# Rescheduling one trip of the pipelined attention pass: PSUM ring order, PE, ScalarE and VectorE orders, K-stack copy moved to ScalarE, routing closed within its own trip

A Trainium2 kernel in raw Bass, reviewed for correctness before it was run.

## The reference

~~~python
import numpy as np
import jax
import jax.numpy as jnp
def _softmax(x, axis=-1):
    return jax.nn.softmax(x, axis=axis)
def _gelu(x):
    return jax.nn.gelu(x, approximate=True)
def _silu(x):
    return jax.nn.silu(x)
def _sigmoid(x):
    return jax.nn.sigmoid(x)
def _layernorm(x, axis=-1, eps=1e-05):
    m = jnp.mean(x, axis=axis, keepdims=True)
    v = jnp.var(x, axis=axis, keepdims=True)
    return (x - m) / jnp.sqrt(v + eps)
def _scatter_add(tgt, idx, src, axis=0):
    return tgt.at[idx].add(src)
def _segment_sum(src, seg, n):
    return jax.ops.segment_sum(src, seg, n)
kernel_name = 'mk_macaron_d1_jaxref_r8_d9d753'
def setup_inputs(seed: int=0):
    np.random.seed(seed)
    _w = jnp.asarray
    def _L0_attn_setup():
        import jax, jax.numpy as jnp
        import numpy as np
        B, S, D_IN, D_OUT, H = (2, 256, 128, 128, 16)
        HD = D_OUT // H
        key = jax.random.key(seed)
        ks = jax.random.split(key, 6)
        scale = 0.02
        return {'x': jax.random.normal(ks[0], (B, S, D_IN), dtype=jnp.float32), 'Wq': jax.random.normal(ks[1], (D_IN, D_OUT), dtype=jnp.float32) * scale, 'Wk': jax.random.normal(ks[2], (D_IN, D_OUT), dtype=jnp.float32) * scale, 'Wv': jax.random.normal(ks[3], (D_IN, D_OUT), dtype=jnp.float32) * scale, 'Wo': jax.random.normal(ks[4], (D_OUT, D_OUT), dtype=jnp.float32) * scale, 'bo': jax.random.normal(ks[5], (D_OUT,), dtype=jnp.float32) * scale}
    _L0_attn_in = _L0_attn_setup()
    def _L0_ffn_setup():
        import jax, jax.numpy as jnp
        import numpy as np
        import math
        B, T, D, H, E, TOPK, CAPF = (4, 256, 128, 16, 8, 2, 2.0)
        HD = D // H
        def layernorm(x, g, b, eps=1e-05):
            m = jnp.mean(x, -1, keepdims=True)
            v = jnp.mean(jnp.square(x - m), -1, keepdims=True)
            return (x - m) * jax.lax.rsqrt(v + eps) * g + b
        def block_forward(x, ln1_g, ln1_b, Wqkv, Wproj, ln2_g, ln2_b, Wgate, W1, b1, W2, b2):
            Bb, Tt, d = x.shape
            hd = HD
            half = hd // 2
            h = layernorm(x, ln1_g, ln1_b)
            qkv = (h @ Wqkv).reshape(Bb, Tt, H, 3 * hd)
            q, k, v = (qkv[..., :hd], qkv[..., hd:2 * hd], qkv[..., 2 * hd:])
            inv_freq = 1.0 / 10000.0 ** (jnp.arange(0, hd, 2, dtype=jnp.float32) / hd)
            ang = jnp.arange(Tt, dtype=jnp.float32)[:, None] * inv_freq
            sin = jnp.sin(ang)[None, :, None, :].astype(x.dtype)
            cos = jnp.cos(ang)[None, :, None, :].astype(x.dtype)
            def rope(t):
                t1, t2 = (t[..., :half], t[..., half:])
                return jnp.concatenate([t1 * cos - t2 * sin, t1 * sin + t2 * cos], -1)
            q, k = (rope(q), rope(k))
            scores = jnp.einsum('bqhd,bkhd->bhqk', q, k) / math.sqrt(hd)
            causal = jnp.tril(jnp.ones((Tt, Tt), dtype=bool))
            scores = jnp.where(causal, scores, jnp.asarray(-1000000000.0, scores.dtype))
            probs = jax.nn.softmax(scores, axis=-1)
            attn = jnp.einsum('bhqk,bkhd->bqhd', probs, v).reshape(Bb, Tt, d) @ Wproj
            x = x + attn
            h2 = layernorm(x, ln2_g, ln2_b)
            flat = h2.reshape(-1, d)
            N = flat.shape[0]
            capacity = int(math.ceil(CAPF * N / E))
            gates = jax.nn.softmax((flat @ Wgate).astype(jnp.float32), -1).astype(flat.dtype)
            _, top_inds = jax.lax.top_k(gates, TOPK)
            mask = jnp.zeros((N, E), dtype=bool).at[jnp.arange(N)[:, None], top_inds].set(True)
            pos = jnp.cumsum(mask.astype(jnp.int32), axis=0) * mask - 1
            keep = (pos < capacity) & mask
            t_flat = jnp.repeat(jnp.arange(N), TOPK)
            e_flat = top_inds.reshape(-1)
            p = pos[t_flat, e_flat]
            kp = keep[t_flat, e_flat]
            p_eff = jnp.where(kp, p, capacity)
            exp_in = jnp.zeros((E, capacity, d), flat.dtype).at[e_flat, p_eff].set(flat[t_flat], mode='drop')
            hmid = jax.nn.gelu(jnp.einsum('ecd,edf->ecf', exp_in, W1) + b1[:, None, :], approximate=False)
            exp_out = jnp.einsum('ecf,efd->ecd', hmid, W2) + b2[:, None, :]
            gate = gates[t_flat, e_flat] * kp.astype(flat.dtype)
            p_g = jnp.minimum(p_eff, capacity - 1)
            moe = jnp.zeros((N, d), flat.dtype).at[t_flat].add(exp_out[e_flat, p_g] * gate[:, None])
            return x + moe.reshape(Bb, Tt, d)
        key = jax.random.key(seed)
        ks = jax.random.split(key, 8)
        s = 0.02
        return {'x': jax.random.normal(ks[0], (B, T, D), jnp.float32), 'ln1_g': jnp.ones((D,), jnp.float32), 'ln1_b': jnp.zeros((D,), jnp.float32), 'Wqkv': jax.random.normal(ks[1], (D, 3 * D), jnp.float32) * s, 'Wproj': jax.random.normal(ks[2], (D, D), jnp.float32) * s, 'ln2_g': jnp.ones((D,), jnp.float32), 'ln2_b': jnp.zeros((D,), jnp.float32), 'Wgate': jax.random.normal(ks[3], (D, E), jnp.float32) * s, 'W1': jax.random.normal(ks[4], (E, D, 4 * D), jnp.float32) * s, 'b1': jnp.zeros((E, 4 * D), jnp.float32), 'W2': jax.random.normal(ks[5], (E, 4 * D, D), jnp.float32) * s, 'b2': jnp.zeros((E, D), jnp.float32)}
    _L0_ffn_in = _L0_ffn_setup()
    _d = {'L0_attn_x': _L0_attn_in['x'], 'L0_attn_Wq': _L0_attn_in['Wq'], 'L0_attn_Wk': _L0_attn_in['Wk'], 'L0_attn_Wv': _L0_attn_in['Wv'], 'L0_attn_Wo': _L0_attn_in['Wo'], 'L0_attn_bo': _L0_attn_in['bo'], 'L0_ffn_ln1_g': _L0_ffn_in['ln1_g'], 'L0_ffn_ln1_b': _L0_ffn_in['ln1_b'], 'L0_ffn_Wqkv': _L0_ffn_in['Wqkv'], 'L0_ffn_Wproj': _L0_ffn_in['Wproj'], 'L0_ffn_ln2_g': _L0_ffn_in['ln2_g'], 'L0_ffn_ln2_b': _L0_ffn_in['ln2_b'], 'L0_ffn_Wgate': _L0_ffn_in['Wgate'], 'L0_ffn_W1': _L0_ffn_in['W1'], 'L0_ffn_b1': _L0_ffn_in['b1'], 'L0_ffn_W2': _L0_ffn_in['W2'], 'L0_ffn_b2': _L0_ffn_in['b2']}
    _x0 = _d['L0_attn_x']
    _d['L0_attn_x'] = jax.random.normal(jax.random.fold_in(jax.random.key(seed), 1), (32, 256, 128), dtype=_x0.dtype)
    del _x0
    return _d
def reference(L0_attn_x, L0_attn_Wq, L0_attn_Wk, L0_attn_Wv, L0_attn_Wo, L0_attn_bo, L0_ffn_ln1_g, L0_ffn_ln1_b, L0_ffn_Wqkv, L0_ffn_Wproj, L0_ffn_ln2_g, L0_ffn_ln2_b, L0_ffn_Wgate, L0_ffn_W1, L0_ffn_b1, L0_ffn_W2, L0_ffn_b2):
    def _L0_attn_ref(x, Wq, Wk, Wv, Wo, bo):
        import jax, jax.numpy as jnp
        import numpy as np
        B, S, D_IN, D_OUT, H = (2, 256, 128, 128, 16)
        HD = D_OUT // H
        b, s, _ = x.shape
        q = (x @ Wq).reshape(b, s, H, HD).transpose(0, 2, 1, 3)
        k = (x @ Wk).reshape(b, s, H, HD).transpose(0, 2, 1, 3)
        v = (x @ Wv).reshape(b, s, H, HD).transpose(0, 2, 1, 3)
        scores = jnp.einsum('bhqd,bhkd->bhqk', q, k) / jnp.sqrt(jnp.float32(HD))
        causal = jnp.tril(jnp.ones((s, s), dtype=bool))
        scores = jnp.where(causal[None, None], scores, -jnp.inf)
        attn = jax.nn.softmax(scores, axis=-1)
        out = jnp.einsum('bhqk,bhkd->bhqd', attn, v)
        out = out.transpose(0, 2, 1, 3).reshape(b, s, D_OUT)
        return out @ Wo + bo
    def _L0_ffn_ref(x, ln1_g, ln1_b, Wqkv, Wproj, ln2_g, ln2_b, Wgate, W1, b1, W2, b2):
        import jax, jax.numpy as jnp
        import numpy as np
        import math
        B, T, D, H, E, TOPK, CAPF = (4, 256, 128, 16, 8, 2, 2.0)
        HD = D // H
        def layernorm(x, g, b, eps=1e-05):
            m = jnp.mean(x, -1, keepdims=True)
            v = jnp.mean(jnp.square(x - m), -1, keepdims=True)
            return (x - m) * jax.lax.rsqrt(v + eps) * g + b
        def block_forward(x, ln1_g, ln1_b, Wqkv, Wproj, ln2_g, ln2_b, Wgate, W1, b1, W2, b2):
            Bb, Tt, d = x.shape
            hd = HD
            half = hd // 2
            h = layernorm(x, ln1_g, ln1_b)
            qkv = (h @ Wqkv).reshape(Bb, Tt, H, 3 * hd)
            q, k, v = (qkv[..., :hd], qkv[..., hd:2 * hd], qkv[..., 2 * hd:])
            inv_freq = 1.0 / 10000.0 ** (jnp.arange(0, hd, 2, dtype=jnp.float32) / hd)
            ang = jnp.arange(Tt, dtype=jnp.float32)[:, None] * inv_freq
            sin = jnp.sin(ang)[None, :, None, :].astype(x.dtype)
            cos = jnp.cos(ang)[None, :, None, :].astype(x.dtype)
            def rope(t):
                t1, t2 = (t[..., :half], t[..., half:])
                return jnp.concatenate([t1 * cos - t2 * sin, t1 * sin + t2 * cos], -1)
            q, k = (rope(q), rope(k))
            scores = jnp.einsum('bqhd,bkhd->bhqk', q, k) / math.sqrt(hd)
            causal = jnp.tril(jnp.ones((Tt, Tt), dtype=bool))
            scores = jnp.where(causal, scores, jnp.asarray(-1000000000.0, scores.dtype))
            probs = jax.nn.softmax(scores, axis=-1)
            attn = jnp.einsum('bhqk,bkhd->bqhd', probs, v).reshape(Bb, Tt, d) @ Wproj
            x = x + attn
            h2 = layernorm(x, ln2_g, ln2_b)
            flat = h2.reshape(-1, d)
            N = flat.shape[0]
            capacity = int(math.ceil(CAPF * N / E))
            gates = jax.nn.softmax((flat @ Wgate).astype(jnp.float32), -1).astype(flat.dtype)
            _, top_inds = jax.lax.top_k(gates, TOPK)
            mask = jnp.zeros((N, E), dtype=bool).at[jnp.arange(N)[:, None], top_inds].set(True)
            pos = jnp.cumsum(mask.astype(jnp.int32), axis=0) * mask - 1
            keep = (pos < capacity) & mask
            t_flat = jnp.repeat(jnp.arange(N), TOPK)
            e_flat = top_inds.reshape(-1)
            p = pos[t_flat, e_flat]
            kp = keep[t_flat, e_flat]
            p_eff = jnp.where(kp, p, capacity)
            exp_in = jnp.zeros((E, capacity, d), flat.dtype).at[e_flat, p_eff].set(flat[t_flat], mode='drop')
            hmid = jax.nn.gelu(jnp.einsum('ecd,edf->ecf', exp_in, W1) + b1[:, None, :], approximate=False)
            exp_out = jnp.einsum('ecf,efd->ecd', hmid, W2) + b2[:, None, :]
            gate = gates[t_flat, e_flat] * kp.astype(flat.dtype)
            p_g = jnp.minimum(p_eff, capacity - 1)
            moe = jnp.zeros((N, d), flat.dtype).at[t_flat].add(exp_out[e_flat, p_g] * gate[:, None])
            return x + moe.reshape(Bb, Tt, d)
        return block_forward(x, ln1_g, ln1_b, Wqkv, Wproj, ln2_g, ln2_b, Wgate, W1, b1, W2, b2)
    x = L0_attn_x
    x = x + 0.5 * _L0_ffn_ref(_layernorm(x, axis=-1), L0_ffn_ln1_g, L0_ffn_ln1_b, L0_ffn_Wqkv, L0_ffn_Wproj, L0_ffn_ln2_g, L0_ffn_ln2_b, L0_ffn_Wgate, L0_ffn_W1, L0_ffn_b1, L0_ffn_W2, L0_ffn_b2)
    x = x + _L0_attn_ref(_layernorm(x, axis=-1), L0_attn_Wq, L0_attn_Wk, L0_attn_Wv, L0_attn_Wo, L0_attn_bo)
    x = x + 0.5 * _L0_ffn_ref(_layernorm(x, axis=-1), L0_ffn_ln1_g, L0_ffn_ln1_b, L0_ffn_Wqkv, L0_ffn_Wproj, L0_ffn_ln2_g, L0_ffn_ln2_b, L0_ffn_Wgate, L0_ffn_W1, L0_ffn_b1, L0_ffn_W2, L0_ffn_b2)
    return x
_drawn_inputs = setup_inputs
def setup_inputs(seed=0):
    import zlib
    import numpy as np
    out = dict(_drawn_inputs(seed))
    spreads = {'L0_ffn_ln1_g': (1.0, 0.6),
     'L0_ffn_ln1_b': (0.0, 0.8),
     'L0_ffn_ln2_g': (1.0, 0.6),
     'L0_ffn_ln2_b': (0.0, 0.8),
     'L0_ffn_b1': (0.0, 0.8),
     'L0_ffn_b2': (0.0, 0.632)}
    factors = {'L0_attn_Wq': 8.0,
     'L0_attn_Wk': 8.0,
     'L0_attn_Wv': 8.0,
     'L0_attn_Wo': 8.0,
     'L0_attn_bo': 3.612,
     'L0_ffn_Wqkv': 8.0,
     'L0_ffn_Wproj': 8.0,
     'L0_ffn_Wgate': 4.389,
     'L0_ffn_W1': 7.902,
     'L0_ffn_W2': 7.174}
    for name, (base, spread) in spreads.items():
        noise = np.random.default_rng([zlib.crc32(name.encode()), seed]).standard_normal(out[name].shape)
        drawn = base * np.exp(spread * noise) if base else spread * noise
        out[name] = jnp.asarray(drawn.astype(out[name].dtype))
    for name, factor in factors.items():
        out[name] = (out[name] * factor).astype(out[name].dtype)
    return out
~~~

## The kernel before

This version passed the check below.

Parts that the change does not touch are left out, as marked.

~~~python
from contextlib import ExitStack
import numpy as np
import concourse.bass as bass
from concourse import mybir
F32 = mybir.dt.float32
BF16 = mybir.dt.bfloat16
I32 = mybir.dt.int32
U32 = mybir.dt.uint32
ALU = mybir.AluOpType
ACT = mybir.ActivationFunctionType
AX = mybir.AxisListType
P = 128
D = 128
H = 16
HD = D // H
NB = 32
T = 2
S = T * P
N = NB * S
E = 8
TOPK = 2
CAP = (2 * N + E - 1) // E
F = 4 * D
FC = F // P
GROUP = 4 * P
EPS = 1e-5
SCALE = float(HD) ** -0.5
BIG = 1e30
JP = H // 2
NQK = 7 * HD
NMAX = 3
DROP = float(1 << 20)
RING = 3
RING_ORDER = [("S0", 1), ("ST0", 0), ("S1", 1), ("ST1", 0), ("S2", 1), ("ST2", 0), ("S3", 1), ("ST3", 0),
              ("PR", -1), ("S4", 1), ("ST4", 0), ("S5", 1), ("ST5", 0), ("QT", 2), ("KT", 2), ("MT", 1),
              ("QKV", 3), ("OT", 0)]
FIRST, LAST = -5, NB + 1
STEADY = (4, NB - 6)
S_UNITS = [(0, 0, 4), (1, 0, 2), (1, 2, 2), (0, 4, 4), (1, 4, 2), (1, 6, 2)]
ST_UNITS = [(0, 0, 2), (0, 2, 2), (1, 0, 4), (0, 4, 2), (0, 6, 2), (1, 4, 4)]
class Seq:
    def __init__(self, reg, const):
        self.reg, self.const, self.par = reg, const, const % 2
    def __add__(self, k):
        return Seq(self.reg, self.const + k)
    def live(self):
        return self.reg is not None or 0 <= self.const < NB
    def count(self, per, extra=0):
        fixed = per * self.const + extra
        return fixed if self.reg is None else self.reg * (2 * per) + fixed
    def of_parity(self, per):
        fixed = per * ((self.const - self.par) // 2 + 1)
        return fixed if self.reg is None else self.reg * per + fixed
def some(value):
    return not isinstance(value, int) or value > 0
def computed(eng, value):
    if not isinstance(value, int):
        eng.compute_val(value)
    return value
# ... lines 60 to 67 left out
def new_semaphore(nc, sems, name):
    sems.append(nc.alloc_semaphore(name=name))
# ... lines 70 to 73 left out
class Ring:
    def __init__(self):
        self.at, n = {}, 0
        self.per = len(RING_ORDER)
        assert self.per % RING == 0
        for b in range(FIRST, LAST + 1):
            for name, ahead in RING_ORDER:
                if 0 <= b + ahead < NB:
                    self.at[name, b + ahead] = n
                    n += 1
    def use(self, name, c):
        ref = c.const if c.reg is None else 8 + c.const
        n = self.at[name, ref]
# ... lines 87 to 91 left out
def attention_pass(nc, kind, r):
# ... lines 93 to 95 left out
    with ExitStack() as ctx:
        def sb(name, shape, dt=F32):
            return ctx.enter_context(nc.sbuf_tensor(f"{name}_{r.tag}", shape, dt))
        def sem(name):
            return new_semaphore(nc, sems, f"{name}_{r.tag}")
        psum = ctx.enter_context(nc.psum_tensor(f"psum_{r.tag}", [P, 8, 512], F32))
# ... lines 102 to 105 left out
        counts_ps = psum[:, 7, S + 2 * T * E:S + 2 * T * E + (T + 1) * E]
        def slot(n):
            return psum[:, 2 * n:2 * n + 2, :]
        z = sb("z", [P, 2, T, D])
# ... lines 110 to 114 left out
        QT = sb("QT", [P, 2, JP, S], BF16)
        KT = sb("KT", [P, 2, JP, S], BF16)
# ... lines 117 to 120 left out
        V = sb("V", [P, 2, T, H, 32])
        probs0 = sb("probs0", [P, H, S])
        probs1 = sb("probs1", [P, H, P])
        OT = sb("OT", [P, 4, S])
# ... lines 125 to 223 left out
        def _(sp):
# ... lines 225 to 231 left out
            for dst, src in loads:
                sp.dma_start(dst, src).then_inc(loaded, 16)
            def load(c):
                if some(due := computed(sp, (c + -2).of_parity(16))):
# ... lines 236 to 240 left out
            def place_max_rows(c):
# ... lines 242 to 244 left out
                for a in range(2):
                    for k in range(NMAX):
                        row, at = 64 * a + NQK + k, (a * NMAX + k) * JP
                        sp.dma_start(QT[row:row + 1, c.par, :, :],
                                     mT[at:at + JP, :]).then_inc(max_rows_in, 16)
            def body(b):
                if r.loads_x and (b + 6).live():
# ... lines 252 to 260 left out
        def _(pe):
            pe.wait_ge(loaded, 16 * n_loads)
            pe.wait_ge(consts_ready, 2)
            def transposed_values(c):
                pe.wait_ge(OT_ready, c.count(2, 2))
                n, uses = ring.use("OT", c)
                if some(uses):
                    pe.wait_ge(drained[n], uses)
                for t in range(T):
                    for s in range(4):
                        last = nc.tensor.transpose(slot(n)[:, t, s * P:(s + 1) * P],
                                                   OT[:, s, t * P:(t + 1) * P], r.identf[:])
                last.then_inc(filled[n], 1)
            def transpose_z(c):
                pe.wait_ge(z_ready, c.count(1, 1))
# ... lines 276 to 281 left out
                last.then_inc(zt_done, 1)
            def qkv(c):
                pe.wait_ge(hT_ready, c.count(1, 1))
                n, uses = ring.use("QKV", c)
                if some(uses):
                    pe.wait_ge(drained[n], uses)
                for t in range(T):
                    last = nc.tensor.matmul(slot(n)[:, t, 0:3 * D], hT[:, t * P:(t + 1) * P], wqkv[:],
                                            start=True, stop=True)
                last.then_inc(filled[n], 1)
            def maxima_unit(u, c):
                t, j0, nj = S_UNITS[u]
                if u == 0:
                    pe.wait_ge(QT_ready, c.count(1, 1))
                    pe.wait_ge(KT_ready, c.count(1, 1))
                n, uses = ring.use(f"S{u}", c)
                if some(uses):
                    pe.wait_ge(drained[n], uses)
                for a in range(2):
                    out = slot(n)[:, a, :].rearrange("p (j k) -> p j k", j=nj)
# ... lines 302 to 304 left out
                for j in range(nj):
                    for a in range(2):
                        out = slot(n)[:, a, :].rearrange("p (j k) -> p j k", j=nj)
                        last = nc.tensor.matmul(out[:, j, :], QT[rows[a], c.par, j0 + j, t * P:(t + 1) * P],
                                                KT[rows[a], c.par, j0 + j, 0:(t + 1) * P],
                                                start=False, stop=True, skip_group_check=True)
                last.then_inc(filled[n], 1)
            def scores_unit(u, c):
                t, j0, nj = ST_UNITS[u]
# ... lines 314 to 316 left out
                if some(uses):
                    pe.wait_ge(drained[n], uses)
                for a in range(2):
                    out = slot(n)[:, a, :].rearrange("p (j q) -> p j q", j=nj)
                    nc.tensor.matmul(out[:, :, 0:P], r.identb[:], r.later[:, None, :].to_broadcast([P, nj, P]),
                                     start=True, stop=False, skip_group_check=True)
                for j in range(nj):
                    for a in range(2):
                        out = slot(n)[:, a, :].rearrange("p (j q) -> p j q", j=nj)
                        last = nc.tensor.matmul(out[:, j, :], KT[rows_m[a], c.par, j0 + j, t * P:(t + 1) * P],
                                                QT[rows_m[a], c.par, j0 + j, t * P:S], start=False, stop=True,
                                                skip_group_check=True)
                last.then_inc(filled[n], 1)
            def values(half, s, c):
                if s == 0:
# ... lines 332 to 345 left out
            def transpose_attn(c):
                pe.wait_ge(attn_ready, c.count(1, 1))
                pe.wait_ge(hT_ready, c.count(1, 4) if c.reg is not None else min(c.const + 4, NB))
                if ffn and some(due := c.count(1)):
                    pe.wait_ge(counts_read, due)
# ... lines 351 to 354 left out
            def project(c):
                pe.wait_ge(attnT_ready, c.count(1, 1))
                n, uses = ring.use("PR", c)
                if some(uses):
                    pe.wait_ge(drained[n], uses)
                for t in range(T):
                    last = nc.tensor.matmul(slot(n)[:, 0, t * D:(t + 1) * D], attnT[:, t * P:(t + 1) * P],
                                            wout[:], start=True, stop=True)
                last.then_inc(filled[n], 1)
            def transpose_z2(c):
                pe.wait_ge(z2_ready, c.count(1, 1))
                pe.wait_ge(hT_ready, c.count(1, 5) if c.reg is not None else min(c.const + 5, NB))
                for t in range(T):
                    last = nc.tensor.transpose(z2_ps[:, t * P:(t + 1) * P], z2[:, c.par, t, :], r.identf[:])
                last.then_inc(z2t_done, 1)
            def router(c):
                pe.wait_ge(h2T_ready, c.count(1, 1))
                for t in range(T):
                    last = nc.tensor.matmul(logits_ps[:, t, :], h2T[:, t * P:(t + 1) * P],
                                            wgate[:], start=True, stop=True)
                last.then_inc(logits_done, 1)
            def counts(c):
                pe.wait_ge(chosen_ready, c.count(1, 1))
                out = counts_ps
# ... lines 379 to 384 left out
            def transpose_stack(name, side, c):
                if name == "QT":
                    pe.wait_ge(part3_ready, c.count(1, 1))
                n, uses = ring.use(name, c)
                if some(uses):
                    pe.wait_ge(drained[n], uses)
                out = slot(n).bitcast(BF16)
                for t in range(T):
                    for j in range(JP):
                        src = stack[:, c.par, side, t * H + 2 * j:t * H + 2 * j + 2, :, :]
                        last = nc.tensor.transpose(out[:, t, j * P:(j + 1) * P],
                                                   src.rearrange("p h s d -> p (h s d)"), r.identb[:])
                last.then_inc(filled[n], 1)
            def transpose_maxima(c):
                due = computed(pe, c.count(1, 1))
                n, uses = ring.use("MT", c)
                uses = computed(pe, uses)
                pe.wait_ge(consts_ready, 2)
                pe.wait_ge(m_ready, due)
                if some(uses):
                    pe.wait_ge(drained[n], uses)
                out = slot(n).bitcast(BF16)
                for t in range(T):
                    last = nc.tensor.transpose(out[0:2 * NMAX * JP, 0, t * P:(t + 1) * P],
                                               mparts[:, t].rearrange("p a k j -> p (a k j)"), r.identb[:])
                last.then_inc(filled[n], 1)
            def body(b):
                for u in range(6):
                    if (b + 1).live():
                        maxima_unit(u, b + 1)
                    if u == 0 and ffn and (b + -2).live():
                        counts(b + -2)
                    if u == 5 and (b + 3).live():
                        transpose_z(b + 3)
                    if b.live():
                        scores_unit(u, b)
                    if u == 2 and (b + -1).live():
                        transpose_attn(b + -1)
                    if u == 3 and (b + -1).live():
                        project(b + -1)
                    if u in (3, 4) and b.live():
                        values(0, u - 3, b)
                if (b + 2).live():
                    transpose_stack("QT", 0, b + 2)
                    transpose_stack("KT", 1, b + 2)
                if ffn and (b + -1).live():
                    transpose_z2(b + -1)
                if b.live():
                    values(1, 0, b)
                if (b + 1).live():
                    transpose_maxima(b + 1)
                if b.live():
                    values(1, 1, b)
                if ffn and (b + -1).live():
                    router(b + -1)
                if (b + 3).live():
                    qkv(b + 3)
                if b.live():
                    transposed_values(b)
            iterations(pe, body)
        @block.scalar
        def _(act):
            act.wait_ge(loaded, 16 * n_loads)
            act.wait_ge(consts_ready, 2)
            def copy_hT(c):
                act.wait_ge(zt_done, c.count(1, 1))
                if ffn:
                    nc.scalar.activation(hT[:], zt_ps, ACT.Identity, scale=g1[:], bias=b1[:]).then_inc(hT_ready, 1)
                else:
                    nc.scalar.activation(hT[:], zt_ps, ACT.Copy).then_inc(hT_ready, 1)
            def copy_qkv(c):
                n, uses = ring.use("QKV", c)
                act.wait_ge(filled[n], uses + 1)
                if some(due := c.count(1)):
                    act.wait_ge(rest_ready, due)
                if some(due := c.count(1, -1)):
                    act.wait_ge(V_ready, due)
                nc.scalar.activation(qk[:].rearrange("p k (t h) d -> p t k (h d)", t=T),
                                     slot(n)[:, :, 0:2 * D].rearrange("p t (k n) -> p t k n", k=2),
                                     ACT.Copy).then_inc(qk_copied, 1)
                nc.scalar.activation(vraw[:, c.par], slot(n)[:, :, 2 * D:3 * D], ACT.Copy).then_inc(drained[n], 1)
            def exponentials(u, c):
                t, j0, nj = ST_UNITS[u]
                n, uses = ring.use(f"ST{u}", c)
                act.wait_ge(filled[n], uses + 1)
                if some(due := c.count(2, -1 + u // 3)):
                    act.wait_ge(pv_done, due)
                dst = (probs0 if t == 0 else probs1)[:, 2 * j0:2 * (j0 + nj), :].rearrange("p (j a) q -> p a j q", a=2)
                nc.scalar.activation(dst, slot(n).rearrange("p a (j q) -> p a j q", j=nj), ACT.Exp,
                                     scale=SCALE).then_inc(probs_ready, 1)
                act.drain().then_inc(drained[n], 1)
            def first_part(c):
                act.wait_ge(rotated if ffn else qk_copied, c.count(1, 1))
                nc.scalar.activation(stack[:, c.par, 0, :, 0:3, :],
                                     qk[:, 0, :, None, :].to_broadcast([P, T * H, 3, HD]), ACT.Copy)
                nc.scalar.activation(stack[:, c.par, 1, :, 0:7:3, :],
                                     qk[:, 1, :, None, :].to_broadcast([P, T * H, 3, HD]),
                                     ACT.Copy).then_inc(part1_ready, 1)
            def second_part(c):
                act.wait_ge(rest_ready, c.count(1, 1))
                nc.scalar.activation(stack[:, c.par, 0, :, 3:6, :],
                                     residual[:, 0, :, None, :].to_broadcast([P, T * H, 3, HD]), ACT.Copy)
                nc.scalar.activation(stack[:, c.par, 1, :, 1:5:3, :],
                                     residual[:, 1, :, None, :].to_broadcast([P, T * H, 2, HD]),
                                     ACT.Copy).then_inc(part2_ready, 1)
            def copy_attnT(c):
                act.wait_ge(at_done, c.count(1, 1))
                if (c + -1).live():
                    k, uses = ring.use("PR", c + -1)
                    act.wait_ge(filled[k], uses + 1)
                nc.scalar.activation(attnT[:], at_ps, ACT.Copy).then_inc(attnT_ready, 1)
            def copy_values(half, c):
                act.wait_ge(pv_done, c.count(2, half + 1))
                if half == 0 and (c + -1).live():
                    k, uses = ring.use("OT", c + -1)
                    act.wait_ge(filled[k], uses + 1)
                nc.scalar.activation(OT[:, 2 * half:2 * half + 2, :].rearrange("p s q -> p (s q)"), o_bank,
                                     ACT.Copy).then_inc(OT_ready, 1)
            def copy_h2T(c):
                act.wait_ge(z2t_done, c.count(1, 1))
                if some(due := c.count(1)):
                    act.wait_ge(logits_done, due)
                nc.scalar.activation(h2T[:], z2_ps, ACT.Identity, scale=g2[:], bias=b2[:]).then_inc(h2T_ready, 1)
            def gate_exp(c):
                act.wait_ge(shift_ready, c.count(1, 1))
                nc.scalar.activation(gexp[:], lshift[:], ACT.Exp).then_inc(gexp_ready, 1)
            def copy_QT(c):
                n, uses = ring.use("QT", c)
                act.wait_ge(filled[n], uses + 1)
                nc.scalar.activation(QT[:, c.par].rearrange("p j (t q) -> p t j q", t=T),
                                     slot(n).bitcast(BF16).rearrange("p t (j q) -> p t j q", j=JP),
                                     ACT.Copy).then_inc(QT_ready, 1)
                act.drain().then_inc(drained[n], 1)
            def place_V(c):
                if some(due := c.count(2, -2)):
                    act.wait_ge(pv_done, due)
                nc.scalar.activation(V[:, c.par, :, :, 0:HD], vraw[:, c.par].rearrange("p t (h d) -> p t h d", d=HD),
                                     ACT.Copy).then_inc(V_ready, 1)
            def body(b):
                if b.live():
                    exponentials(0, b)
                    exponentials(1, b)
                if (b + 2).live():
                    first_part(b + 2)
                if b.live():
                    exponentials(2, b)
                if (b + -1).live():
                    copy_attnT(b + -1)
                if b.live():
                    exponentials(3, b)
                if (b + 2).live():
                    second_part(b + 2)
                if b.live():
                    copy_values(0, b)
                    exponentials(4, b)
                if (b + 3).live():
                    copy_hT(b + 3)
                if b.live():
                    exponentials(5, b)
                if (b + 2).live():
                    copy_QT(b + 2)
                if ffn and (b + -1).live():
                    copy_h2T(b + -1)
                if b.live():
                    copy_values(1, b)
                if (b + 3).live():
                    copy_qkv(b + 3)
                if ffn and (b + -1).live():
                    gate_exp(b + -1)
                if (b + 2).live():
                    place_V(b + 2)
            iterations(act, body)
        @block.vector
        def _(dve):
            for par in range(2):
                nc.vector.memset(stack[:, par], 0.0)
                nc.vector.memset(V[:, par], 0.0)
            if ffn:
                nc.vector.memset(carry[:], 0.0)
            dve.drain()
            for par in range(2):
                nc.vector.memset(stack[:, par, 1, :, 7, 0:NMAX], 1.0)
                last = nc.vector.memset(V[:, par, :, :, HD:HD + 1], 1.0)
            last.then_inc(consts_ready, 2)
            dve.wait_ge(loaded, 16 * n_loads)
            def tokens(buf, c, t):
                return buf[:, bass.ds(c.count(S, t * D), D)]
            def ln_stats(k, src):
                for t in range(T):
                    nc.vector.bn_stats(stats[:, k, t, :], src(t))
# ... lines 575 to 578 left out
                nc.vector.tensor_scalar(var_eps[:, k, :], mv[:, k, :, 1], EPS, None,
                                        ALU.add).then_inc(var_ready[k], 1)
            def ln_apply(k, c, dst, src):
                dve.wait_ge(rstd_ready[k], c.count(1, 1))
                mean_of = 0 if k == 1 else k
                for t in range(T):
                    last = nc.vector.tensor_scalar(dst(t), src(t), mv[:, mean_of, t, 0:1], rstd[:, k, t:t + 1],
                                                   ALU.subtract, ALU.mult)
                return last
            def combine(c):
                dve.wait_ge(gathered[c.par], c.of_parity(16 * T * TOPK))
                for k in range(TOPK):
                    for t in range(T):
                        n = t * TOPK + k
                        nc.vector.scalar_tensor_tensor(moe[:, t, :], eo[:, c.par, n, :],
                                                       r.gate[:, bass.ds(c.count(T * TOPK, n), 1)],
                                                       tokens(r.Y, c, t) if k == 0 else moe[:, t, :],
                                                       ALU.mult, ALU.add)
                    dve.drain()
# ... lines 598 to 602 left out
            def norm_values(c):
                dve.drain()
                n, uses = ring.use("OT", c)
                dve.wait_ge(filled[n], uses + 1)
                src = slot(n).rearrange("p t (h r) -> p t h r", r=32)
                nc.vector.reciprocal(rden[:], src[:, :, :, HD])
# ... lines 609 to 614 left out
                last.then_inc(attn_ready, 1)
                dve.drain().then_inc(drained[n], 1)
            def maxima(u, c):
                t, j0, nj = S_UNITS[u]
                n, uses = ring.use(f"S{u}", c)
                dve.wait_ge(filled[n], uses + 1)
                dst = nmax[:, t * H:(t + 1) * H].rearrange("p (j a) -> p a j", a=2)[:, :, j0:j0 + nj]
                nc.vector.tensor_reduce(dst, slot(n).rearrange("p a (j k) -> p a j k", j=nj), AX.X, ALU.max,
                                        negate=True).then_inc(drained[n], 1)
            def maxima_parts(c):
                m = [mparts[:, :, :, k, :] for k in range(NMAX)]
                whole = nmax[:].rearrange("p (t j a) -> p t a j", t=T, a=2)
# ... lines 627 to 638 left out
                                        qk[:].rearrange("p k h d -> p (k h) d"),
                                        stack[:, c.par].rearrange("p k h s d -> p (k h) s d")[:, :, 0, :],
                                        ALU.subtract).then_inc(rest_ready, 1)
            def third_part(c):
                dve.wait_ge(part2_ready, c.count(1, 1))
                nc.vector.tensor_tensor(stack[:, c.par, 0, :, 6, :], residual[:, 0],
                                        stack[:, c.par, 0, :, 4, :], ALU.subtract)
                nc.vector.tensor_tensor(stack[:, c.par, 1, :, 2:6:3, :],
                                        residual[:, 1, :, None, :].to_broadcast([P, T * H, 2, HD]),
                                        stack[:, c.par, 1, :, 4:5, :].to_broadcast([P, T * H, 2, HD]),
                                        ALU.subtract).then_inc(part3_ready, 1)
            def copy_mT(c):
                n, uses = ring.use("MT", c)
                dve.wait_ge(filled[n], uses + 1)
                if some(due := c.count(96)):
                    dve.wait_ge(max_rows_in, due)
                nc.vector.tensor_copy(mT[:], slot(n).bitcast(BF16)[0:2 * NMAX * JP, 0, 0:S]).then_inc(mT_ready, 1)
                dve.drain().then_inc(drained[n], 1)
            def copy_KT(c):
                n, uses = ring.use("KT", c)
                dve.wait_ge(filled[n], uses + 1)
                nc.vector.tensor_copy(KT[:, c.par].rearrange("p j (t q) -> p t j q", t=T),
                                      slot(n).bitcast(BF16).rearrange("p t (j q) -> p t j q", j=JP)
                                      ).then_inc(KT_ready, 1)
                dve.drain().then_inc(drained[n], 1)
            def residual_sum(c):
                n, uses = ring.use("PR", c)
                dve.wait_ge(filled[n], uses + 1)
                out = r.Y if ffn else r.X
                for t in range(T):
                    last = nc.vector.tensor_tensor(tokens(out, c, t), tokens(out, c, t),
                                                   slot(n)[:, 0, t * D:(t + 1) * D], ALU.add)
                last.then_inc(drained[n], 1)
                dve.drain()
                if not ffn:
                    for t in range(T):
                        nc.vector.tensor_tensor(tokens(out, c, t), tokens(out, c, t), bias[:], ALU.add)
            def route_shift(c):
                dve.wait_ge(logits_done, c.count(1, 1))
                nc.vector.tensor_reduce(nlmax[:], logits_ps, AX.X, ALU.max, negate=True)
                dve.drain()
                nc.vector.tensor_tensor(lshift[:], logits_ps, nlmax[:, :, None].to_broadcast([P, T, E]),
                                        ALU.add).then_inc(shift_ready, 1)
                dve.drain().then_inc(logits_read, 1)
            def route_choose(c):
                dve.wait_ge(gexp_ready, c.count(1, 1))
                nc.vector.tensor_reduce(gsum[:], gexp[:], AX.X, ALU.add)
# ... lines 686 to 708 left out
                nc.vector.tensor_tensor(chosen[:], onehot[:, :, 0, :], onehot[:, :, 1, :],
                                        ALU.add).then_inc(chosen_ready, 1)
            def route_queue(c):
                dve.wait_ge(counts_done, c.count(1, 1))
                nc.vector.tensor_tensor(count[:], counts_ps[:, 0:T * E].rearrange("p (t e) -> p t e", e=E),
                                        carry[:, None, :].to_broadcast([P, T, E]), ALU.add)
                dve.drain()
                nc.vector.tensor_tensor(carry[:], counts_ps[:, T * E:(T + 1) * E], carry[:],
                                        ALU.add).then_inc(counts_read, 1)
                nc.vector.tensor_tensor(picked[:], onehot[:],
                                        count[:, :, None, :].to_broadcast([P, T, TOPK, E]), ALU.mult)
                dve.drain()
                if some(due := computed(dve, c.count(1))):
                    dve.wait_ge(consts_ready, 2)
                    dve.wait_ge(placed, due)
                nc.vector.tensor_reduce(pos[:].rearrange("p (t k) -> p t k", t=T), picked[:], AX.X,
                                        ALU.add).then_inc(pos_ready, 1)
            def body(b):
                if (b + -1).live():
                    norm_values(b + -1)
                if (b + 1).live():
                    maxima(0, b + 1)
                    maxima(1, b + 1)
                if ffn and (b + -2).live():
                    route_queue(b + -2)
                if (b + 1).live():
                    maxima(2, b + 1)
                if (b + 2).live():
                    rest(b + 2)
                if (b + 1).live():
                    maxima(3, b + 1)
                if (b + -1).live():
                    residual_sum(b + -1)
                    if ffn:
                        ln_stats(2, lambda t: tokens(r.Y, b + -1, t))
                if (b + 1).live():
                    maxima(4, b + 1)
                if (b + 2).live():
                    third_part(b + 2)
                if ffn and (b + 4).live():
                    dve.drain()
                    if r.loads_x:
                        dve.wait_ge(x_loaded[(b + 4).par], (b + 4).of_parity(16))
                    ln_stats(0, lambda t: tokens(r.X, b + 4, t))
                if (b + 1).live():
                    maxima(5, b + 1)
                if ffn and (b + -1).live():
                    if some(due := (b + -3).of_parity(16 * T * TOPK)):
                        dve.wait_ge(sent[(b + -1).par], due)
                    ln_apply(2, b + -1, lambda t: z2[:, (b + -1).par, t, :],
                             lambda t: tokens(r.Y, b + -1, t)).then_inc(z2_ready, 1)
                if (b + 1).live():
                    maxima_parts(b + 1)
                if (b + 2).live():
                    copy_KT(b + 2)
                if (b + 1).live():
                    copy_mT(b + 1)
                if not ffn and (b + 4).live():
                    combine(b + 4)
                    ln_stats(0, lambda t: tokens(r.X, b + 4, t))
                if ffn and (b + -1).live():
                    route_shift(b + -1)
                    route_choose(b + -1)
                if (b + 4).live():
                    if some(due := (b + 4).count(1, -1)):
                        dve.wait_ge(zt_done, due)
                    if ffn:
                        ln_apply(0, b + 4, lambda t: tokens(r.Y, b + 4, t), lambda t: tokens(r.X, b + 4, t))
                    ln_apply(1 if ffn else 0, b + 4, lambda t: z[:, (b + 4).par, t, :],
                             lambda t: tokens(r.X, b + 4, t)).then_inc(z_ready, 1)
            iterations(dve, body)
        @block.gpsimd
        def _(pool):
            pool.sem_inc(begun, 1)
            last_slot = pool.to_reg(E * CAP - 1)
            def root(k, c):
                pool.wait_ge(var_ready[k], c.count(1, 1))
                nc.gpsimd.tensor_tensor(rstd[:, k, :], var_eps[:, k, :], r.minus_half[:, 0:T],
                                        ALU.pow).then_inc(rstd_ready[k], 1)
            def root_again(c):
                first, second, v = rstd[:, 0, :], rstd[:, 1, :], again[:]
                pool.drain()
                nc.gpsimd.tensor_tensor(v, mv[:, 0, :, 1], first, ALU.mult)
                pool.drain()
                nc.gpsimd.tensor_tensor(v, v, first, ALU.mult)
                pool.drain()
                nc.gpsimd.tensor_scalar(v, v, EPS, None, ALU.add)
                pool.drain()
                nc.gpsimd.tensor_tensor(v, v, r.minus_half[:, 0:T], ALU.pow)
# ... lines 798 to 820 left out
            def route_place(c):
# ... lines 822 to 836 left out
                if some(due := computed(pool, (c + -2).of_parity(16 * T * TOPK))):
                    pool.wait_ge(begun, 1)
                    pool.wait_ge(sent[c.par], due)
                nc.gpsimd.tensor_copy(send_to[:, c.par, :], send_f[:]).then_inc(send_ready, 1)
            def send(c):
# ... lines 842 to 844 left out
                for t in range(T):
                    for k in range(TOPK):
                        n = t * TOPK + k
                        nc.gpsimd.indirect_dma_start(
                            out=r.expert_in, out_offset=bass.IndirectOffsetOnAxis(send_to[:, c.par, n:n + 1], 0),
                            in_=z2[:, c.par, t, :], in_offset=None, bounds_check=last_slot,
                            oob_is_err=False).then_inc(sent[c.par], 16)
            def gather(c):
                if some(due := computed(pool, c.count(1, -1))):
# ... lines 854 to 883 left out
            if ffn:
                for par in range(2):
                    pool.wait_ge(sent[par], 16 * T * TOPK * NB // 2)
    give_back(nc, sems)
def expert_pass(nc, r):
# ... lines 889 to 892 left out
    with ExitStack() as ctx:
        def sb(name, shape, dt=F32):
            return ctx.enter_context(nc.sbuf_tensor(f"{name}_{r.tag}", shape, dt))
        def sem(name):
            return new_semaphore(nc, sems, f"{name}_{r.tag}")
        psum = ctx.enter_context(nc.psum_tensor(f"psum_{r.tag}", [P, 8, 512], F32))
# ... lines 899 to 928 left out
        class Group:
            def __init__(self, reg, const):
                self.reg, self.const, self.par = reg, const, const % 2
            def count(self, per, extra=0):
                fixed = per * self.const + extra
                return fixed if self.reg is None else self.reg * (groups * per) + fixed
            def of_parity(self, per):
                fixed = per * ((self.const - self.par) // 2 + 1)
                return fixed if self.reg is None else self.reg * (groups // 2 * per) + fixed
# ... lines 938 to 1003 left out
        def _(pe):
            def transpose_in(g):
                pe.wait_ge(rows_in[g.par], g.of_parity(16))
                if some(due := g.count(1)):
                    pe.wait_ge(xT_ready, due)
# ... lines 1009 to 1104 left out
def last_pass(nc, r):
    sems = []
    with ExitStack() as ctx:
        def sb(name, shape, dt=F32):
            return ctx.enter_context(nc.sbuf_tensor(f"{name}_{r.tag}", shape, dt))
        def sem(name):
            return new_semaphore(nc, sems, f"{name}_{r.tag}")
        K = T * TOPK
# ... lines 1113 to 1150 left out
        def _(dve):
            def tokens(buf, c, t):
                return buf[:, bass.ds(c.count(S, t * D), D)]
            def combine(c):
                dve.wait_ge(gathered[c.par], c.of_parity(16 * K))
                if some(due := (c + -2).of_parity(16)):
                    dve.wait_ge(stored[c.par], due)
# ... lines 1158 to 1188 left out
def macaron(nc, inp, out):
# ... lines 1190 to 1200 left out
    r.expert_in = nc.dram_tensor("expert_in", [E * CAP, D], F32, kind="Internal").ap()
    r.expert_out = nc.dram_tensor("expert_out", [E * CAP, D], F32, kind="Internal").ap()
    with ExitStack() as ctx:
        def sb(name, shape, dt=F32):
            return ctx.enter_context(nc.sbuf_tensor(name, shape, dt))
# ... lines 1206 to 1219 left out
        made, zeroed = (nc.alloc_semaphore(name=n) for n in ("made", "zeroed"))
# ... lines 1221 to 1273 left out
def kernel(**inputs):
# ... lines 1275 to 1278 left out
    aps = {k: nc.dram_tensor(f"in_{k}", v.shape, mybir.dt.from_np(v.dtype), kind="ExternalInput").ap()
           for k, v in arrays.items()}
    out = nc.dram_tensor("out", (NB, S, D), F32, kind="ExternalOutput").ap()
# ... lines 1282 to 1285 left out
~~~

## The change

The change reorders one trip of the software-pipelined attention pass so that the chain from attention output through projection, second layer norm, router and expert counts finishes within one trip instead of spilling into the next. The attention transpose and projection move one unit earlier. The z and z2 transposes go between score units and the router behind the last one, and `counts` and `route_queue` now serve `b + -1` at the end of the trip. The copy of the transposed K stack moves from VectorE to ScalarE through a shared `copy_stack`, and `RING_ORDER` is rewritten to match the new order in which PE fills the three PSUM slots.

~~~diff
--- before.py
+++ after.py
@@ -30,11 +30,11 @@
 NQK = 7 * HD
 NMAX = 3
 DROP = float(1 << 20)
 RING = 3
-RING_ORDER = [("S0", 1), ("ST0", 0), ("S1", 1), ("ST1", 0), ("S2", 1), ("ST2", 0), ("S3", 1), ("ST3", 0),
-              ("PR", -1), ("S4", 1), ("ST4", 0), ("S5", 1), ("ST5", 0), ("QT", 2), ("KT", 2), ("MT", 1),
-              ("QKV", 3), ("OT", 0)]
+RING_ORDER = [("S0", 1), ("ST0", 0), ("S1", 1), ("ST1", 0), ("S2", 1), ("ST2", 0), ("PR", -1), ("S3", 1),
+              ("ST3", 0), ("S4", 1), ("ST4", 0), ("S5", 1), ("ST5", 0), ("QKV", 3), ("QT", 2), ("KT", 2),
+              ("MT", 1), ("OT", 0)]
 FIRST, LAST = -5, NB + 1
 STEADY = (4, NB - 6)
 S_UNITS = [(0, 0, 4), (1, 0, 2), (1, 2, 2), (0, 4, 4), (1, 4, 2), (1, 6, 2)]
 ST_UNITS = [(0, 0, 2), (0, 2, 2), (1, 0, 4), (0, 4, 2), (0, 6, 2), (1, 4, 4)]
@@ -411,35 +411,35 @@
             def body(b):
                 for u in range(6):
                     if (b + 1).live():
                         maxima_unit(u, b + 1)
-                    if u == 0 and ffn and (b + -2).live():
-                        counts(b + -2)
-                    if u == 5 and (b + 3).live():
-                        transpose_z(b + 3)
                     if b.live():
                         scores_unit(u, b)
+                    if u == 1 and (b + -1).live():
+                        transpose_attn(b + -1)
                     if u == 2 and (b + -1).live():
-                        transpose_attn(b + -1)
-                    if u == 3 and (b + -1).live():
                         project(b + -1)
                     if u in (3, 4) and b.live():
                         values(0, u - 3, b)
+                    if u == 3 and (b + 3).live():
+                        transpose_z(b + 3)
+                    if u == 4 and ffn and (b + -1).live():
+                        transpose_z2(b + -1)
+                    if u == 5 and ffn and (b + -1).live():
+                        router(b + -1)
+                if (b + 3).live():
+                    qkv(b + 3)
                 if (b + 2).live():
                     transpose_stack("QT", 0, b + 2)
                     transpose_stack("KT", 1, b + 2)
-                if ffn and (b + -1).live():
-                    transpose_z2(b + -1)
                 if b.live():
                     values(1, 0, b)
                 if (b + 1).live():
                     transpose_maxima(b + 1)
                 if b.live():
                     values(1, 1, b)
                 if ffn and (b + -1).live():
-                    router(b + -1)
-                if (b + 3).live():
-                    qkv(b + 3)
+                    counts(b + -1)
                 if b.live():
                     transposed_values(b)
             iterations(pe, body)
         @block.scalar
@@ -507,14 +507,14 @@
                 nc.scalar.activation(h2T[:], z2_ps, ACT.Identity, scale=g2[:], bias=b2[:]).then_inc(h2T_ready, 1)
             def gate_exp(c):
                 act.wait_ge(shift_ready, c.count(1, 1))
                 nc.scalar.activation(gexp[:], lshift[:], ACT.Exp).then_inc(gexp_ready, 1)
-            def copy_QT(c):
-                n, uses = ring.use("QT", c)
+            def copy_stack(name, dst, done, c):
+                n, uses = ring.use(name, c)
                 act.wait_ge(filled[n], uses + 1)
-                nc.scalar.activation(QT[:, c.par].rearrange("p j (t q) -> p t j q", t=T),
+                nc.scalar.activation(dst.rearrange("p j (t q) -> p t j q", t=T),
                                      slot(n).bitcast(BF16).rearrange("p t (j q) -> p t j q", j=JP),
-                                     ACT.Copy).then_inc(QT_ready, 1)
+                                     ACT.Copy).then_inc(done, 1)
                 act.drain().then_inc(drained[n], 1)
             def place_V(c):
                 if some(due := c.count(2, -2)):
                     act.wait_ge(pv_done, due)
@@ -523,35 +523,35 @@
             def body(b):
                 if b.live():
                     exponentials(0, b)
                     exponentials(1, b)
+                if (b + -1).live():
+                    copy_attnT(b + -1)
                 if (b + 2).live():
                     first_part(b + 2)
                 if b.live():
                     exponentials(2, b)
-                if (b + -1).live():
-                    copy_attnT(b + -1)
-                if b.live():
                     exponentials(3, b)
                 if (b + 2).live():
                     second_part(b + 2)
-                if b.live():
-                    copy_values(0, b)
-                    exponentials(4, b)
                 if (b + 3).live():
                     copy_hT(b + 3)
                 if b.live():
-                    exponentials(5, b)
-                if (b + 2).live():
-                    copy_QT(b + 2)
+                    exponentials(4, b)
+                    copy_values(0, b)
                 if ffn and (b + -1).live():
                     copy_h2T(b + -1)
                 if b.live():
-                    copy_values(1, b)
+                    exponentials(5, b)
                 if (b + 3).live():
                     copy_qkv(b + 3)
                 if ffn and (b + -1).live():
                     gate_exp(b + -1)
+                if (b + 2).live():
+                    copy_stack("QT", QT[:, (b + 2).par], QT_ready, b + 2)
+                    copy_stack("KT", KT[:, (b + 2).par], KT_ready, b + 2)
+                if b.live():
+                    copy_values(1, b)
                 if (b + 2).live():
                     place_V(b + 2)
             iterations(act, body)
         @block.vector
@@ -653,15 +653,8 @@
                 if some(due := c.count(96)):
                     dve.wait_ge(max_rows_in, due)
                 nc.vector.tensor_copy(mT[:], slot(n).bitcast(BF16)[0:2 * NMAX * JP, 0, 0:S]).then_inc(mT_ready, 1)
                 dve.drain().then_inc(drained[n], 1)
-            def copy_KT(c):
-                n, uses = ring.use("KT", c)
-                dve.wait_ge(filled[n], uses + 1)
-                nc.vector.tensor_copy(KT[:, c.par].rearrange("p j (t q) -> p t j q", t=T),
-                                      slot(n).bitcast(BF16).rearrange("p t (j q) -> p t j q", j=JP)
-                                      ).then_inc(KT_ready, 1)
-                dve.drain().then_inc(drained[n], 1)
             def residual_sum(c):
                 n, uses = ring.use("PR", c)
                 dve.wait_ge(filled[n], uses + 1)
                 out = r.Y if ffn else r.X
@@ -726,57 +719,52 @@
             def body(b):
                 if (b + -1).live():
                     norm_values(b + -1)
                 if (b + 1).live():
-                    maxima(0, b + 1)
-                    maxima(1, b + 1)
-                if ffn and (b + -2).live():
-                    route_queue(b + -2)
-                if (b + 1).live():
-                    maxima(2, b + 1)
+                    for u in range(3):
+                        maxima(u, b + 1)
                 if (b + 2).live():
                     rest(b + 2)
-                if (b + 1).live():
-                    maxima(3, b + 1)
                 if (b + -1).live():
                     residual_sum(b + -1)
                     if ffn:
                         ln_stats(2, lambda t: tokens(r.Y, b + -1, t))
                 if (b + 1).live():
+                    maxima(3, b + 1)
                     maxima(4, b + 1)
+                if ffn and (b + -1).live():
+                    if some(due := (b + -3).of_parity(16 * T * TOPK)):
+                        dve.wait_ge(sent[(b + -1).par], due)
+                    ln_apply(2, b + -1, lambda t: z2[:, (b + -1).par, t, :],
+                             lambda t: tokens(r.Y, b + -1, t)).then_inc(z2_ready, 1)
                 if (b + 2).live():
                     third_part(b + 2)
-                if ffn and (b + 4).live():
+                if (b + 1).live():
+                    maxima(5, b + 1)
+                if ffn and (b + -1).live():
+                    route_shift(b + -1)
+                if (b + 4).live():
+                    if not ffn:
+                        combine(b + 4)
                     dve.drain()
                     if r.loads_x:
                         dve.wait_ge(x_loaded[(b + 4).par], (b + 4).of_parity(16))
                     ln_stats(0, lambda t: tokens(r.X, b + 4, t))
                 if (b + 1).live():
-                    maxima(5, b + 1)
+                    maxima_parts(b + 1)
                 if ffn and (b + -1).live():
-                    if some(due := (b + -3).of_parity(16 * T * TOPK)):
-                        dve.wait_ge(sent[(b + -1).par], due)
-                    ln_apply(2, b + -1, lambda t: z2[:, (b + -1).par, t, :],
-                             lambda t: tokens(r.Y, b + -1, t)).then_inc(z2_ready, 1)
-                if (b + 1).live():
-                    maxima_parts(b + 1)
-                if (b + 2).live():
-                    copy_KT(b + 2)
+                    route_choose(b + -1)
                 if (b + 1).live():
                     copy_mT(b + 1)
-                if not ffn and (b + 4).live():
-                    combine(b + 4)
-                    ln_stats(0, lambda t: tokens(r.X, b + 4, t))
-                if ffn and (b + -1).live():
-                    route_shift(b + -1)
-                    route_choose(b + -1)
                 if (b + 4).live():
                     if some(due := (b + 4).count(1, -1)):
                         dve.wait_ge(zt_done, due)
                     if ffn:
                         ln_apply(0, b + 4, lambda t: tokens(r.Y, b + 4, t), lambda t: tokens(r.X, b + 4, t))
                     ln_apply(1 if ffn else 0, b + 4, lambda t: z[:, (b + 4).par, t, :],
                              lambda t: tokens(r.X, b + 4, t)).then_inc(z_ready, 1)
+                if ffn and (b + -1).live():
+                    route_queue(b + -1)
             iterations(dve, body)
         @block.gpsimd
         def _(pool):
             pool.sem_inc(begun, 1)
~~~

## The check

The check is the build for the chip, then a run in the instruction-level simulator with its race detector on. The run must end, and the outputs must be finite and agree with the reference within bounds. The ways it can end:

A. it passes
B. a data race: two accesses to the same memory (SBUF, PSUM or DRAM) that nothing orders, a PSUM bank conflict among them
C. a semaphore race: a wait that different increments can meet, or an increment or clear that is not ordered with a wait and can change what the wait sees
D. deadlock or hang: instructions wait on each other for ever, whether the build finds the cycle, the simulator stops, or the run times out
E. NaN or inf turns up in an output or on the way
F. wrong values: finite, but they differ from the reference by more than the check allows
G. a read of memory that was never written or still holds another tile's data, or an access out of bounds
H. the build refuses the kernel: no space, an operand or instruction that the hardware rules do not allow, or a check of the builder such as low-precision accumulation
I. the chip stops the program with an error

## The review, before the run

**Ring slots (banks 0-5).** PE now fills S0 ST0 S1 ST1 S2 ST2 PR S3 ST3 S4 ST4 S5 ST5 QKV QT KT MT OT. This is the new `RING_ORDER` entry for entry, still 18 long and divisible by `RING`. Entry k waits for the drain of entry k-3:
- S4 waits for PR (`residual_sum`, now before `maxima(3)`).
- QKV waits for ST4, QT for S5, KT for ST5.
- MT waits for QKV, OT for QT.
- The next trip's S0 waits for KT, ST0 for MT and S1 for OT.

Each of these drains comes early enough in its engine's order. The short trips were also traced. At b=-1, S2(0) waits for KT(0), which ScalarE drained at b=-2. At b=31, ST5 waits for PR(30). At b=30, MT(31) waits for ST4.

**Bank 7.** The Trainium skill's PSUM page says two engines on one bank and quadrant collide even at different addresses, so every pair needs an order. The old PE cycle was at(c), z(c+4), z2(c), router(c), counts(c), with counts in the next trip. The new cycle is identical; counts just falls at the end of the same trip.
- at to z: `project` waits for `attnT_ready`.
- z to z2: `hT_ready, c.count(1, 5)`, which is b+4.
- z2 to router: `h2T_ready`.
- router to counts: `chosen_ready`, which VectorE raises after its drained logits reads.
- counts(b-1) to at(b): `counts_read` >= b, raised after the drain behind the first read.

Without a live z2, `qkv` waits for `hT_ready` before the next z.

**Bank 6.** Moving `copy_values(0, b)` behind `exponentials(4, b)` is safe. PE issues `values(0, 1, b)` after ST4 in any case, and the second half still needs `OT_ready`.

**KT and QT.** `copy_stack(b + 2)` overwrites the parity that `scores_unit(5, b)` reads. Its `filled` wait covers a transpose issued after ST5(b), so PE order protects both buffers. The `max_rows_in` wait for trip b also precedes it.

**Deadlock, steady trip.** ScalarE's `copy_hT` needs z at u=3, which needs ST2, S2, the previous trip's `z_ready` and this trip's `copy_attnT`, which stands earlier on ScalarE. `copy_h2T` needs z2 at u=4, and so `ln_apply(2)`, behind `maxima(4)`. The router follows ST5 on PE and needs `copy_h2T`, which precedes ScalarE's ST5. `gate_exp` needs `route_shift`, which stands after `maxima(5)`. `counts` needs `route_choose`, and `route_queue` needs `counts`. No edge runs backwards.

**Routing buffers.** `route_queue(b-1)` needs `placed` >= b-1, so `route_place(b-2)`, whose `pos_ready` came from the previous trip. `chosen` is rewritten only after the previous `route_queue` saw `counts_done`. `carry`, `count` and `onehot` keep their order and drains. With `LAST = NB + 1`, routing of 31 ends at b=32, and Pool still has b=33 to send it.

**VectorE hazards.** Without ffn, `combine` is followed by `dve.drain()` before `ln_stats(0)`. `maxima_parts` directly followed `maxima(5)` in the old non-ffn pass, so its own synchronisation must suffice. `residual` goes to `third_part` through `rest_ready` and `part2_ready`. The `x_loaded` wait is now reachable without ffn, but SP's own load is also gated by `r.loads_x` alone, so the flag must be false there.

**V and qk.** `place_V(b + 2)` waits for `pv_done` >= 2b+2, both halves of b. `copy_qkv(b + 3)` still waits for `rest_ready` >= b+3.

**Least trusted place.** The Pool body is unchanged and not shown. `ln_apply(2, b + -1)` now stands before `ln_stats(0, b + 4)`; formerly it stood after. If Pool ran `root(0, b + 4)` before `root(2, b + -1)`, VectorE and Pool would wait on each other. The old VectorE order took the k=2 statistics first, which makes `root(2)` first the natural order. A `rotate(b + 3)` ahead of `root(2)` would already have hung the passing version.

Numerics, shapes and dtypes are untouched; ScalarE already made the same bf16 PSUM copy for QT.

Chances: A 82, B 5, C 2, D 7, E 0.5, F 1.5, G 0.5, H 1, I 0.5.

Forecast: A

## The result

The version passed the check.

## Which parts matter

Each of these was run through the same check:

- the change without its part at lines 554 to 739 (from `if (b + 2).live():`) of the kernel before: deadlocked ("DeadlockException: Deadlock detected! / simulate(): machine quiescent with 19 timeline(s) still parked — deadlock: /   core 0 I-139: parked on SemWait { wait: SyncWait { sync_type: semaphore, id: 132, ant_name: Some("mT_ready_f1"), wait_mode: sem_ge_imm, wait_value: Some(1), wait_reg: None }, receive_overhead_ns: 0 }")

## Why

The version passed. The run with a part left out decides one thing. The rest below is reading, which the pass agrees with but does not test line by line.

**Left-out run.** Counted in the diff, old lines 554 to 739 hold four edits. One inserts the two `copy_stack` calls and `copy_values(1, b)` in the ScalarE body. One deletes `copy_KT`'s definition. Two are the first two edits of the VectorE body, the second of which ends at `maxima(3, b + 1)`. The old `copy_QT` and `copy_KT` calls lie outside that range and stay removed, so without this part no engine copies a transposed stack.

In code order, PE runs `transpose_stack("QT", 0, b + 2)` in trip b=-2 for c=0. In trip b=-1 it opens with `maxima_unit(0, 0)`, whose first wait is `pe.wait_ge(QT_ready, c.count(1, 1))`, a value of 1 that nothing raises. VectorE's `maxima(0, 0)` then never sees its slot filled, and `copy_mT(0)` stands behind it. The printed wait, `mT_ready_f1` at 1, is therefore downstream; in the printed code only `copy_mT` raises that semaphore. The two `copy_stack` calls on ScalarE are needed together with the deletions.

**Ring order.** The new list equals PE's fill order, and entry k reuses the slot of entry k-3. With the old list, QKV is entry 16 and QT entry 13. PE now issues `qkv(b + 3)` first and `transpose_stack("QT", 0, b + 2)` after it. QKV would wait for a drain of QT data that PE had not yet written, a deadlock (not run).

**VectorE against PE.** S4 is entry 9 and PR entry 6, so `maxima_unit(4, b + 1)` waits for `residual_sum`. VectorE has `residual_sum` before `maxima(4, b + 1)`. The reverse order would park VectorE on S4 and PE on PR's drain (not run).

**The shared side bank.** Its uses still go attention, z, z2, logits, counts. `project` waits for `attnT_ready` before `transpose_z`. `transpose_z2` waits for `hT_ready, c.count(1, 5)`, the copy of z(b+3). `counts` waits for `chosen_ready`, which VectorE raises after `dve.drain().then_inc(logits_read, 1)`. The next `transpose_attn` waits for `counts_read`. Placing `transpose_z` before `project` could let PE write while ScalarE may still read `at_ps`, if the two share a bank and the lines left out of `transpose_z` hold no wait for that copy (not run). The layout of these tiles is left out above; of them only `counts_ps` is printed with its bank, 7.

**QT and KT parity.** `copy_stack` for b+2 overwrites what `scores_unit(5, b)` reads. The copy waits for `filled[n], uses + 1`, raised by transposes that follow that unit on PE. The Trainium skill's TensorE page says matmuls complete in program order, so the reads are finished by then.

**Routing.** `route_queue(b + -1)` is last in VectorE's trip. It needs `counts(b + -1)`, which needs `route_choose(b + -1)`, earlier on VectorE. Its `placed` wait asks for the block before, whose `pos_ready` came in the previous trip.

**Not settled.** The single left-out run removes a producer altogether. It says nothing on how much slack the other moves have, nor on Pool's order, which is left out above. That Pool serves `root(2, b-1)` without needing `ln_stats(0, b + 4)` first follows only from the pass.

## On a chip

The Trainium skill's PSUM page says two engines that meet on one bank and 32-partition quadrant raise an error on trn2 and can corrupt data, so the hand-built order of the side bank must also hold under the chip's timing. No run on a chip is shown, and none shows whether the new order is faster.

## The review in hindsight

The forecast was right. The deciding steps were the ring table worked entry by entry ("Entry k waits for the drain of entry k-3") and the walk of the chain from `ln_apply(2)` through router, `gate_exp` and `counts` to `route_queue`, which found no edge running backwards. Both rest mainly on printed lines.

The place it trusted least, Pool's order of `root(2)` and `root(0)`, was a fair doubt. `ln_apply(2, b + -1)` really does move ahead of `ln_stats(0, b + 4)`, and the lines that would close it are left out above. The pass shows that this build has no such cycle.

One small gap: it spoke of bank 6 and bank 7 as settled, though of the tiles outside the ring slots only `counts_ps` is printed with a bank. It also gave little room to the moved copies as the only source of `QT_ready` and `KT_ready`, which is what the left-out run turned on; it covered their overwrite order instead. Neither changed the forecast.

## What to carry to other kernels

When work moves from one engine's program to another's, check that each semaphore increment the old copy made is still made exactly once; here, leaving out the insertion while keeping the removals deadlocked the run, and by reading the wait that the tool named stands further down the chain than the missing increment. In a deadlock report, follow the printed semaphore back to the engine that should raise it before blaming the waiter. When a slot ring is driven by a static list, compare that list with the producer's issue order entry by entry, and then check that each draining engine reaches its drain before anything that depends on the reuse.
